# A change to a kernel

A Trainium2 kernel in raw Bass. Each change is traced through the code before it is run; then its result is given, and at the end why.

## The inputs

From the reference program:

~~~python
kernel_name = 'mk_lm_tower_d1_tok_ids2048_r4_aa84c8'
~~~

The reference program's inputs, by name, type and shape:

~~~text
x: int32 [8, 1024]
L0_tok_frequencies: float32 [50257, 64]
L0_tok_phases: float32 [50257, 64]
L0_tok_amplitudes: float32 [50257, 64]
L0_tok_W_proj: float32 [512, 128]
L0_tok_b_proj: float32 [512]
L0_tok_token_bias: float32 [50257, 512]
L0_attn_q_w: float32 [512, 512]
L0_attn_q_b: float32 [512]
L0_attn_k_w: float32 [512, 512]
L0_attn_k_b: float32 [512]
L0_attn_v_w: float32 [512, 512]
L0_attn_v_b: float32 [512]
L0_attn_o_w: float32 [512, 512]
L0_attn_o_b: float32 [512]
L0_ffn_gate_w: float32 [32, 512]
L0_ffn_bias: float32 [32]
L0_ffn_w_gate: float32 [32, 256, 512]
L0_ffn_w_up: float32 [32, 256, 512]
L0_ffn_w_down: float32 [32, 512, 256]
L0_ffn_sg: float32 [256, 512]
L0_ffn_su: float32 [256, 512]
L0_ffn_sd: float32 [512, 256]
~~~

## The kernel

This version passes the check below. Parts that the changes do not touch are left out, as marked.

~~~python
from contextlib import ExitStack
import concourse.bass as bass
from concourse import mybir
F32 = mybir.dt.float32
BF16 = mybir.dt.bfloat16
I32 = mybir.dt.int32
U32 = mybir.dt.uint32
ALU = mybir.AluOpType
ACT = mybir.ActivationFunctionType
AXX = mybir.AxisListType.X
EXP_LN_TABLES = "natural_log_exp_and_others"
P = 128
NB, T = 8, 1024
D = 512
DC = D // P
NF = 64
H, HD = 16, 32
G = H * HD // P
HG = H // G
NT = T // P
E, TOPK, INNER, CAP = 32, 6, 256, 192
MC = INNER // P
HALF = T // 2
# ... lines 24 to 27 left out
NROW = NF * 3 + D
XROW = D + 1 + E
TOKENS = NB * T
SLOT_T = CAP // 2
NEG = -1e30
def wait_from_1(eng, sem, value):
    if isinstance(value, int) and value <= 0:
        return
    eng.wait_ge(sem, value)
# ... lines 37 to 41 left out
        self.eng, self.sem, self.before, self.n = eng, sem, before, 0
    def done(self, instruction):
        instruction.then_inc(self.sem, 1)
        self.n += 1
# ... lines 46 to 55 left out
def embed(nc, io, dram):
    with ExitStack() as ctx:
        def sb(name, shape, dt=F32):
            return ctx.enter_context(nc.sbuf_tensor("e_" + name, shape, dt))
        def sem(name):
            return ctx.enter_context(nc.semaphore("e_" + name))
        w_proj = sb("w_proj", [P, D])
# ... lines 63 to 68 stand in the diff
        empty_slots = sb("empty_slots", [SLOT_T, 2, XROW])
        spare = sb("spare", [SLOT_T, 2])
        index_all = sb("index_all", [P, NB * NT], I32)
        index = sb("index", [P, 2, NT], I32)
        rows = [sb(f"rows{p}", [P, NT, NROW]) for p in range(2)]
        theta = sb("theta", [P, NT, NF])
# ... lines 75 to 79 left out
        waves_t = sb("waves_t", [P, NT, P])
        hidden = [sb(f"hidden{p}", [P, NT, D]) for p in range(2)]
        stats = sb("stats", [P, NT, 6])
        moments = sb("moments", [P, NT, 2])
# ... lines 84 to 86 left out
        ps_wave = [ctx.enter_context(nc.psum_tensor(f"e_ps_wave{p}", [P, 512], F32)) for p in range(2)]
        ps_hid = [ctx.enter_context(nc.psum_tensor(f"e_ps_hid{p}", [P, 512], F32)) for p in range(2)]
        ps_tr = [ctx.enter_context(nc.psum_tensor(f"e_ps_tr{p}", [P, 512], F32)) for p in range(2)]
        consts_in = sem("consts_in")
        slots_set = sem("slots_set")
        slots_out = sem("slots_out")
# ... lines 93 to 99 stand in the diff
        wave_ps_full = sem("wave_ps_full")
        waves_t_done = sem("waves_t_done")
# ... lines 102 to 118 left out
        def _(sp):
# ... lines 120 to 127 left out
            with sp.Fori(0, NB // 2) as pair:
# ... lines 129 to 132 left out
                for p in range(2):
                    b = pair * 2 + p
                    sp.wait_ge(residual_done, NT * (b + 1))
                    sp.dma_start(dram["hidden"][b].rearrange("(t p) d -> p t d", p=P),
                                 hidden[p][:]).then_inc(hidden_out[p], 16)
                    sp.wait_ge(normed_t_done, NT * (b + 1) + TWO)
                    sp.dma_start(dram["normed_t"][b], normed_t[p][:]).then_inc(normed_out[p], 16)
            sp.dma_start(io["out"][TOKENS:TOKENS + CAP, :].rearrange("(j p) x -> p j x", p=SLOT_T),
                         empty_slots[:, :, 0:D]).then_inc(slots_out, 16)
            sp.wait_ge(slots_out, 16 * (E + 1))
            for p in range(2):
                sp.wait_ge(hidden_out[p], 16 * (NB // 2) + 16)
                sp.wait_ge(normed_out[p], 16 * (NB // 2) + 16)
        @block.gpsimd
# ... lines 147 to 152 stand in the diff
            nc.gpsimd.tensor_copy(empty_slots[:, :, D], spare[:]).then_inc(slots_set, 1)
            with pool.Fori(0, NB // 2) as pair:
                for p in range(2):
                    b = pair * 2 + p
                    pool.wait_ge(rows_free[p], pair + 1)
                    nc.gpsimd.tensor_copy(index[:, p, :], index_all[:, bass.ds(b * NT, NT)]).then_inc(index_done, 1)
                    wait_apart(pool, index_done, b + 1, passed)
                    for t in range(NT):
# ... lines 161 to 172 stand in the diff
                        pool.wait_ge(normed_done, NT * b + t + 1)
                        nc.gpsimd.tensor_tensor(hidden[p][:, t, :], hidden[p][:, t, :], b_out[:],
                                                ALU.add).then_inc(residual_done, 1)
        @block.vector
        def _(dve):
            for p in range(2):
                dve.sem_inc(rows_free[p], 1)
            dve.sem_inc(hidden_done, TWO)
            dve.wait_ge(consts_in, 16 * N_CONSTS)
            with dve.Fori(0, NB // 2) as pair:
                for p in range(2):
# ... lines 184 to 203 left out
                    nc.vector.scalar_tensor_tensor(angle_abs[:], angle[:], -1.0, angle[:], ALU.mult, ALU.max).then_inc(angles_done, 1)
                    dve.wait_ge(sines_done, 2 * b + 2)
                    dve.wait_ge(wave_ps_full, 2 * b + TWO)
# ... lines 207 to 213 stand in the diff
                        nc.vector.tensor_tensor(hidden[p][:, t, :], ps_hid[t % 2][:], rows[p][:, t, 3 * NF:NROW],
                                                ALU.add).then_inc(hidden_done, 1)
                        dve.wait_ge(hidden_done, NT * b + t + 1 + TWO)
                        chain.done(nc.vector.bn_stats(stats[:, t, :], hidden[p][:, t, :]))
                        chain.wait_apart(passed)
                        chain.done(nc.vector.bn_aggr(moments[:, t, :], stats[:, t, :]))
                    chain.wait()
                    nc.vector.tensor_copy(deviation[:], moments[:, :, 1]).then_inc(variance_done, 1)
                    dve.sem_inc(rows_free[p], 1)
# ... lines 223 to 231 left out
        def _(act):
            act.sem_inc(waves_t_done, 1)
            act.sem_inc(normed_t_done, TWO)
            with act.Fori(0, NB // 2) as pair:
                for p in range(2):
# ... lines 237 to 250 left out
                    for t in range(NT):
                        act.wait_ge(tr_ps_full, NT * b + t + 5)
                        nc.scalar.activation(normed_t[p][:, :, t * P:(t + 1) * P],
                                             ps_tr[t % 2][:].rearrange("p (c m) -> p c m", c=DC),
                                             ACT.Identity).then_inc(normed_t_done, 1)
        @block.tensor
        def _(pe):
            pe.sem_inc(tr_ps_full, 4)
# ... lines 259 to 264 stand in the diff
                    pe.wait_ge(waves_done, b + 1)
                    pe.wait_ge(waves_t_done, 2 * b + 1)
                    for t in range(NT):
                        mm = nc.tensor.transpose(ps_wave[t // 4][:, (t % 4) * P:(t % 4 + 1) * P], waves[:, t, :], ident[:])
                        if t % 4 == 3:
                            mm.then_inc(wave_ps_full, 1)
# ... lines 271 to 277 stand in the diff
                        pe.wait_ge(normed_t_done, NT * b + t + 1)
                        for c in range(DC):
                            mm = nc.tensor.transpose(ps_tr[t % 2][:, c * P:(c + 1) * P],
                                                     normed[:, t % 4, c * P:(c + 1) * P], ident[:])
                        mm.then_inc(tr_ps_full, 1)
ITEMS = [(half, j, h) for half in range(2) for j in range(NT * (half + 1) // 2) for h in range(HG)]
N_ITEMS = len(ITEMS)
HALF_ITEMS = HG * NT // 2
LAG = 3
# ... lines 287 to 292 stand in the diff
N_ROW_USES = len(ROWS) + 2
PROJECTIONS = [("q", 0), ("k", 0), ("q", 1), ("k", 1), ("v", 0), ("v", 1)]
N_PROJ = len(PROJECTIONS)
QUARTERS = 4
Q_SLOTS = 11
def plan(step_projects, tail):
# ... lines 299 to 311 left out
    if step_projects:
        first = 2 if tail else 0
# ... lines 314 to 322 left out
def attend(nc, io, dram):
    with ExitStack() as ctx:
        def sb(name, shape, dt=F32):
            return ctx.enter_context(nc.sbuf_tensor("a_" + name, shape, dt))
        def ps(name):
            return ctx.enter_context(nc.psum_tensor("a_" + name, [P, 512], F32))
        def sem(name):
            return ctx.enter_context(nc.semaphore("a_" + name))
# ... lines 331 to 337 left out
        ident, ident_b = sb("ident", [P, P]), sb("ident_b", [P, P], BF16)
# ... lines 339 to 342 left out
        token = sb("token", [P, 2])
# ... lines 344 to 350 left out
        attn_t = sb("attn_t", [P, G, T])
        exact = [sb(f"exact{p}", [P, HALF]) for p in range(2)]
        rest = sb("rest", [P, HALF])
        hi, mid, lo = ([sb(f"{n}{p}", [P, HALF], BF16) for p in range(2)] for n in ("hi", "mid", "lo"))
        row_max = sb("row_max", [P, NT, HG, 2])
        max_cols = sb("max_cols", [P, NT, P], BF16)
        max_rows = sb("max_rows", [P, T], BF16)
# ... lines 358 to 364 stand in the diff
        rstd, variance, square = sb("rstd", [P, 2]), sb("variance", [P, 2]), sb("square", [P, 2])
        gate_e = sb("gate_e", [P, 2 * P])
        inner_t = sb("inner_t", [P, MC, 2 * P])
        minus_abs, plus, soft_e, soft_w, soft_ln, soft, score, ranked, chosen = (
# ... lines 369 to 377 stand in the diff
        ps_rows = [ps(f"ps_rows{k}") for k in range(2)]
        ps_scores = [ps(f"ps_scores{k}") for k in range(2)]
        ps_attn, ps_sum = ps("ps_attn"), ps("ps_sum")
        ps_dense = [ps(f"ps_dense{k}") for k in range(2)]
        consts_in, consts_made = sem("consts_in"), sem("consts_made")
        normed_in = sem("normed_in")
        dense_full = [sem(f"dense_full{k}") for k in range(2)]
        dense_free = [sem(f"dense_free{k}") for k in range(2)]
        hi_done, rest_done, mid_done, lo_done = (sem(n) for n in ("hi_done", "rest_done", "mid_done", "lo_done"))
        q_parts_out, k_parts_out, stacks_in = sem("q_parts_out"), sem("k_parts_out"), sem("stacks_in")
        rows_full, rows_done, max_done, max_rows_in = (
# ... lines 389 to 395 stand in the diff
        var_done, rstd_log, rstd_guessed, normed_done = (
# ... lines 397 to 400 left out
        counted, placed, scattered, rows_free = (sem(n) for n in ("counted", "placed", "scattered", "rows_free"))
# ... lines 402 to 414 left out
        def dense_before(s, tails, n):
            return N_PROJ // 2 * (s + 1) + PER_QUARTER * QUARTERS // 2 * tails + n // 2
        def shape(n):
            half, j, h = ITEMS[n]
# ... lines 419 to 428 left out
        def number_of(uses, kind, arg):
            return next(n for slot in uses for k, a, n in slot if (k, a) == (kind, arg))
        block = ctx.enter_context(nc.Block())
        @block.sync
        def _(sp):
# ... lines 434 to 443 left out
            def write_parts(s, p, k):
                cols = slice(k // 2 * HALF, (k // 2 + 1) * HALF)
# ... lines 446 to 451 left out
            def read_stacks(s, p, k):
                cols = slice(k // 2 * HALF, (k // 2 + 1) * HALF)
# ... lines 454 to 492 left out
            def step(s, g, p, b=None, last=False, tail_b=None):
                uses = plan(not last, tail_b is not None)
                if tail_b is not None:
                    for j in range(2):
                        load_hidden(tail_b, 0, j)
                if not last:
                    stacks(s + 1, 1 - p)
                if g == 2 and b is not None:
                    sp.wait_ge(dense_full[1], dense_before(s, b, 0) + N_PROJ // 2)
                    load_normed(b + 1)
                if tail_b is not None:
                    for q in range(QUARTERS - 1):
                        tail(s, tail_b, q, uses)
                if not last:
                    move_maxima(s + 1, 1 - p)
                if tail_b is not None:
                    tail(s, tail_b, QUARTERS - 1, uses)
# ... lines 510 to 519 left out
            for j in range(2):
                load_hidden(NB - 1, 0, j)
            for q in range(QUARTERS):
                tail(FINAL - 1, NB - 1, q, plan(False, True))
            for j in range(2):
                sp.wait_ge(out_stored[j], FREE + 16 * QUARTERS * NB)
            sp.wait_ge(scattered, SCATTERS * QUARTERS * NB)
# ... lines 527 to 533 stand in the diff
            nc.gpsimd.memset(row_max[:], NEG)
            nc.gpsimd.memset(counts[:], 0.0).then_inc(consts_made, 1)
# ... lines 536 to 542 left out
            def scatter(b, q):
                wait_apart(pool, placed, QUARTERS * b + q + 1, passed)
# ... lines 545 to 552 stand in the diff
                uses = plan(not last, tail_b is not None)
                for n in range(N_ITEMS):
                    for kind, arg, _ in uses[n]:
# ... lines 556 to 562 stand in the diff
            with pool.Fori(0, NB - 1) as b:
                for g in (1, 2, 3):
                    step(b * G + g)
                step(b * G + G, tail_b=b)
            for g in (1, 2, 3):
# ... lines 568 to 573 stand in the diff
            act.wait_ge(consts_in, 16 * N_CONSTS)
            nc.scalar.mul(q_b[:], q_b[:], SCALE).then_inc(consts_made, 1)
            act.wait_ge(consts_made, N_MADE)
            def take_projection(s, g, k, bank, before):
                wait_from_1(act, rest_done, 4 * s + k - 1)
                act.wait_ge(dense_full[bank], before + 1)
                bias, scale = (q_b, SCALE) if k % 2 == 0 else (k_b, 1.0)
                nc.scalar.activation(exact[k % 2][:], ps_dense[bank][:], ACT.Identity, bias=bias[:, g:g + 1],
                                     scale=scale).then_inc(dense_free[bank], 1)
            def soften(s, n):
                width = shape(n)[4]
                wait_from_1(act, attn_added, N_ITEMS * s + n - N_PROBS + 1)
# ... lines 586 to 591 stand in the diff
                act.wait_ge(rstd_log, x + 1)
                nc.scalar.activation(rstd[:], rstd[:], ACT.Exp, scale=-0.5).then_inc(rstd_guessed, 1)
            def take_turned(j, bank, before):
                act.wait_ge(dense_full[bank], before + 1)
                nc.scalar.activation(rows_t[:, :, j * P:(j + 1) * P],
                                     ps_dense[bank][:].rearrange("p (c m) -> p c m", c=DC),
                                     ACT.Identity).then_inc(dense_free[bank], 1)
            def soften_gate(x, m, bank, before):
                wait_from_1(act, inner_done, MC * x + m)
                act.wait_ge(dense_full[bank], before + 1)
                nc.scalar.activation(gate_e[:], ps_dense[bank][:, 0:2 * P], ACT.Exp, scale=-1.0).then_inc(gate_e_done, 1)
# ... lines 603 to 612 left out
            def dense(s, g, tails, slot, tail_b):
                for kind, arg, n in slot:
# ... lines 615 to 624 left out
                    elif kind == "turn":
                        take_turned(j, bank, before)
                    elif kind == "route":
                        soft_plus(x)
                    elif kind == "up":
# ... lines 630 to 649 stand in the diff
        def _(dve):
            dve.wait_ge(consts_in, 16 * N_CONSTS)
            nc.vector.tensor_copy(ident_b[:], ident[:])
            nc.vector.tensor_copy(before_b[:], before_f)
            nc.vector.tensor_scalar(mask_b[:], before_f, NEG, None, ALU.mult)
# ... lines 655 to 683 left out
            def maxima(s):
                dve.wait_ge(rows_done, N_ROW_USES * s + len(ROWS))
                cols = max_cols[:].rearrange("p i (h d) -> p i h d", d=HD)[:, :, :, 0]
                nc.vector.tensor_tensor(cols, row_max[:, :, :, 0], row_max[:, :, :, 1], ALU.max).then_inc(max_done, 1)
                wait_from_1(dve, max_rows_in, 16 * HG * s)
# ... lines 689 to 702 stand in the diff
                nc.vector.tensor_tensor(hidden[j][:], ps_dense[bank][:], hidden[j][:], ALU.add).then_inc(dense_free[bank], 1)
                dve.wait_ge(dense_free[bank], before + 1)
                chain.done(nc.vector.bn_stats(stats[:, j, :], hidden[j][:]))
                chain.wait_apart(passed)
                chain.done(nc.vector.bn_aggr(moments[:, j, :], stats[:, j, :]))
# ... lines 708 to 714 stand in the diff
                chain.done(nc.vector.tensor_tensor(square[:], square[:], variance[:], ALU.mult))
                chain.wait()
                chain.done(nc.vector.tensor_scalar(square[:], square[:], -0.5, 1.5, ALU.mult, ALU.add))
                chain.wait()
                chain.done(nc.vector.tensor_tensor(rstd[:], rstd[:], square[:], ALU.mult))
# ... lines 720 to 726 stand in the diff
                dve.wait_ge(dense_full[bank], before + 1)
                chain.done(nc.vector.tensor_scalar(plus[:], logits, 0.0, None, ALU.max))
# ... lines 729 to 747 left out
            def choose(x, chain):
# ... lines 749 to 775 left out
                for j in range(2):
                    chain.done(nc.vector.tensor_copy(counts_b[:, j, :], counts[:]))
                    chain.wait()
                    instruction = nc.vector.tensor_tensor(counts[:], counts[:], chosen[:, j, :], ALU.add)
                    if j == 0:
                        chain.done(instruction)
# ... lines 782 to 788 stand in the diff
                                        ALU.mult).then_inc(dense_free[bank], 1)
                chain.done(nc.vector.tensor_tensor(chosen[:], chosen[:], score[:], ALU.mult))
                chain.wait()
                chain.done(nc.vector.tensor_reduce(total[:], chosen[:], AXX, ALU.add))
                dve.wait_ge(dense_free[bank], before + 1)
                chain.done(nc.vector.tensor_reduce(place[:], at_top[:], AXX, ALU.add))
                chain.wait()
                chain.done(nc.vector.reciprocal(total_inv[:], total[:]))
                chain.done(nc.vector.tensor_scalar(over[:], place[:], float(CAP), float(E * CAP), ALU.is_ge, ALU.mult))
                chain.done(nc.vector.scalar_tensor_tensor(place[:], top_f[:, :, 0:TOPK], float(CAP), place[:],
# ... lines 799 to 811 stand in the diff
                chain.done(nc.vector.tensor_scalar(gate_e[:], gate_e[:], 1.0, None, ALU.add))
                chain.wait()
                chain.done(nc.vector.reciprocal(gate_e[:], gate_e[:]))
                chain.wait()
                chain.done(nc.vector.tensor_tensor(gate_e[:], g, gate_e[:], ALU.mult))
                chain.wait()
                nc.vector.tensor_tensor(gate_e[:], u, gate_e[:], ALU.mult).then_inc(dense_free[bank], 1)
# ... lines 819 to 823 left out
            def dense(s, g, p, tails, slot, tail_b, chains):
                for kind, arg, n in slot:
# ... lines 826 to 845 left out
                        if j == 1:
                            choose(x, chain)
# ... lines 848 to 859 stand in the diff
                for n in range(N_ITEMS):
# ... lines 861 to 875 stand in the diff
                        maxima(s + 1)
            for k, (kind, half) in enumerate(PROJECTIONS):
                if kind == "v":
                    take_values(0, 0, 0, half, k % 2, k // 2)
# ... lines 880 to 884 left out
            step(0, 0, 0, 0, first=True)
            with dve.Fori(0, NB - 1) as b:
                for g in (1, 2, 3):
                    step(b * G + g, g, g % 2, b)
# ... lines 889 to 895 stand in the diff
                dense(FINAL - 1, 0, 0, NB - 1, slot, NB - 1, chains)
        @block.tensor
        def _(pe):
            pe.wait_ge(consts_in, 16 * N_CONSTS)
            pe.wait_ge(consts_made, N_MADE)
            def project(s, g, kind, half, bank, before):
                wait_from_1(pe, dense_free[bank], before)
                w = {"q": q_w, "k": k_w, "v": v_w}[kind]
                if kind == "v":
                    for t in range(NT // 2):
                        tile = half * NT // 2 + t
                        for c in range(DC):
                            mm = nc.tensor.matmul(ps_dense[bank][:, t * P:(t + 1) * P], normed_t[:, c, tile * P:(tile + 1) * P],
                                                  w[:, c, g * P:(g + 1) * P], start=(c == 0), stop=(c == DC - 1))
                else:
                    for c in range(DC):
                        mm = nc.tensor.matmul(ps_dense[bank][:], w[:, c, g * P:(g + 1) * P],
# ... lines 913 to 922 left out
            def turn_maxima(s):
                pe.wait_ge(max_done, s + 1)
                for k in range(2):
                    pe.wait_ge(rows_done, N_ROW_USES * s + len(ROWS) + k - 1)
                    for i in range(NT // 2):
                        mm = nc.tensor.matmul(ps_rows[k][:, i * P:(i + 1) * P], max_cols[:, k * NT // 2 + i, :],
                                              ident_b[:], start=True, stop=True)
                    mm.then_inc(rows_full, 1)
            def scores(s, p, n):
                half, j, h, i0, width = shape(n)
                if n == 0:
                    pe.wait_ge(max_rows_in, 16 * HG * (s + 1))
                wait_from_1(pe, exp_done, N_ITEMS * s + n - 1)
# ... lines 936 to 941 left out
            def attend_item(s, p, n, tails):
                half, j, h, i0, width = shape(n)
                if n == 0:
# ... lines 945 to 951 stand in the diff
                last_j = (half + 1) * NT // 2 - 1
                nc.tensor.matmul(ps_attn[heads, at], values[p][:, j, heads], probs[n % N_PROBS][:, 0:width],
                                 start=(j == 0), stop=(j == last_j))
                nc.tensor.matmul(ps_sum[heads, at], ones[:], probs[n % N_PROBS][:, 0:width],
                                 start=(j == 0), stop=(j == last_j)).then_inc(attn_added, 1)
            def out_project(b, q, j, bank, before):
                wait_from_1(pe, dense_free[bank], before)
                pe.wait_ge(heads_done, 2 * G * b + 2 * G - (1 if q < QUARTERS // 2 else 0))
                tile = 2 * q + j
                for g in range(G):
# ... lines 962 to 972 stand in the diff
                for j in range(2):
                    for c in range(DC):
                        mm = nc.tensor.matmul(ps_dense[bank][:, j * E:(j + 1) * E], rows_t[:, c, j * P:(j + 1) * P],
                                              router_w[:, c, :], start=(c == 0), stop=(c == DC - 1))
                mm.then_inc(dense_full[bank], 1)
            def up(m, bank, before):
                wait_from_1(pe, dense_free[bank], before)
                for k, w in enumerate((sg, su)):
                    for c in range(DC):
                        mm = nc.tensor.matmul(ps_dense[bank][:, k * 2 * P:(k + 1) * 2 * P], w[:, c, m * P:(m + 1) * P],
                                              rows_t[:, c, :], start=(c == 0), stop=(c == DC - 1))
                mm.then_inc(dense_full[bank], 1)
            def down(x, j, bank, before):
                wait_from_1(pe, dense_free[bank], before)
                pe.wait_ge(inner_done, MC * (x + 1))
                for m in range(MC):
                    mm = nc.tensor.matmul(ps_dense[bank][:], inner_t[:, m, j * P:(j + 1) * P], sd[:, m, :],
                                          start=(m == 0), stop=(m == MC - 1))
                mm.then_inc(dense_full[bank], 1)
            def count_earlier(x, bank, before):
# ... lines 993 to 996 left out
                nc.tensor.matmul(ps_dense[bank][:, 0:2 * E], ones_b[:], counts_b[:].rearrange("p j e -> p (j e)"),
                                 start=False, stop=True).then_inc(dense_full[bank], 1)
            def dense(s, g, tails, uses, slot, tail_b):
                for kind, arg, n in slot:
# ... lines 1001 to 1005 left out
                    x = tail_b * QUARTERS + q
# ... lines 1007 to 1013 stand in the diff
                            pe.wait_ge(dense_free[n_turn % 2], dense_before(s, tails, n_turn) + 1)
# ... lines 1015 to 1017 left out
                    elif kind == "down":
# ... lines 1019 to 1021 left out
            def step(s, g, p, tails, first=False, last=False, tail_b=None, b_next=None):
                uses = plan(not last, tail_b is not None)
                for n in range(N_ITEMS):
                    scores(s, p, n)
                    if not last:
                        for k in row_items(n):
                            row_scores(s + 1, 1 - p, k)
                    if n >= LAG:
                        attend_item(s, p, n - LAG, tails)
                    elif not first:
                        attend_item(s - 1, 1 - p, N_ITEMS + n - LAG, tails)
                    if b_next is not None and n == 0:
                        pe.wait_ge(normed_in, 16 * (b_next + 1))
                    dense(s, (g + 1) % G, tails, uses, uses[n], tail_b)
                    if n == MAX_SLOT and not last:
                        turn_maxima(s + 1)
# ... lines 1038 to 1052 left out
            uses = plan(False, True)
            for slot in uses:
                dense(FINAL - 1, 0, NB - 1, uses, slot, NB - 1)
def experts(nc, io, dram):
    with ExitStack() as ctx:
        def sb(name, shape, dt=F32):
            return ctx.enter_context(nc.sbuf_tensor("x_" + name, shape, dt))
        def sem(name):
            return ctx.enter_context(nc.semaphore("x_" + name))
        ident = sb("ident", [P, P])
        w_gate, w_up = ([sb(f"{n}{p}", [P, DC, INNER]) for p in range(2)] for n in ("w_gate", "w_up"))
        w_down = [sb(f"w_down{p}", [P, MC, D]) for p in range(2)]
        rows = [sb(f"rows{p}", [SLOT_T, 2, XROW]) for p in range(2)]
# ... lines 1066 to 1071 left out
        ps_turn, ps_up, ps_y = ([ctx.enter_context(nc.psum_tensor(f"x_{n}{k}", [P, 512], F32)) for k in range(2)]
                                for n in ("ps_turn", "ps_up", "ps_y"))
        ident_in = sem("ident_in")
        rows_in, up_in, down_in = ([sem(f"{n}{p}") for p in range(2)] for n in ("rows_in", "up_in", "down_in"))
        turn_full, rows_t_done, up_full, gate_e_done = (
            sem(n) for n in ("turn_full", "rows_t_done", "up_full", "gate_e_done"))
        gate_step, inner_done, marks_done, down_full, y_done, added = (
# ... lines 1079 to 1107 left out
        def _(pe):
            def turn(e, pair, p):
                pe.wait_ge(rows_in[p], 16 * (pair + 1))
                for j in range(2):
                    wait_from_1(pe, rows_t_done, 2 * (e - 1) + j + 1)
                    for c in range(DC):
                        mm = nc.tensor.transpose(ps_turn[j][:, c * SLOT_T:(c + 1) * SLOT_T],
                                                 rows[p][:, j, c * P:(c + 1) * P], ident[0:SLOT_T, 0:SLOT_T])
                    mm.then_inc(turn_full, 1)
            def expert(pair, p, last=False):
# ... lines 1118 to 1120 left out
                for m in range(MC):
                    wait_from_1(pe, inner_done, MC * (e - 1) + m + 1)
                    for k, w in enumerate((w_gate[p], w_up[p])):
                        for c in range(DC):
# ... lines 1125 to 1132 stand in the diff
                    wait_from_1(pe, y_done, 2 * (e - 1) + j + 1)
                    for m in range(MC):
                        mm = nc.tensor.matmul(ps_y[j][0:SLOT_T, :], inner_t[p][:, m, j * SLOT_T:(j + 1) * SLOT_T],
                                              w_down[p][:, m, :], start=(m == 0), stop=(m == MC - 1))
                    mm.then_inc(down_full, 1)
# ... lines 1138 to 1143 stand in the diff
            def take_turned(e, p):
                for j in range(2):
                    act.wait_ge(turn_full, 2 * e + j + 1)
                    nc.scalar.activation(rows_t[p][:, :, j * SLOT_T:(j + 1) * SLOT_T],
                                         ps_turn[j][:, 0:DC * SLOT_T].rearrange("p (c m) -> p c m", c=DC),
                                         ACT.Identity).then_inc(rows_t_done, 1)
# ... lines 1150 to 1159 left out
        def _(dve):
# ... lines 1161 to 1165 left out
            def expert(pair, p, last=False):
                e = pair * 2 + p
                chain = Chain(dve, gate_step, 3 * MC * e)
                for m in range(MC):
                    g, u = ps_up[m][:, 0:CAP], ps_up[m][:, CAP:2 * CAP]
                    dve.wait_ge(gate_e_done, MC * e + m + 1)
                    chain.done(nc.vector.tensor_scalar(gate_e[m][:], gate_e[m][:], 1.0, None, ALU.add))
                    chain.wait()
                    chain.done(nc.vector.reciprocal(gate_e[m][:], gate_e[m][:]))
                    chain.wait()
# ... lines 1176 to 1190 stand in the diff
                e = pair * 2 + p
                for j in range(2):
                    wait_apart(pool, y_done, 2 * e + j + 1, passed)
                    wait_apart(pool, added, 16 * (2 * e + j), passed)
                    nc.gpsimd.indirect_dma_start(
                        io["out"], bass.IndirectOffsetOnAxis(ap=index[p][:, j:j + 1], axis=0), y[p][:, j, :],
                        None, compute_op=ALU.add).then_inc(added, 16)
            for_experts(pool, add)
            pool.wait_ge(added, 32 * E)
def build(nc, io):
    dram = {
        "hidden": nc.dram_tensor("d_hidden", (NB, T, D), F32, kind="Internal").ap(),
        "normed_t": nc.dram_tensor("d_normed_t", (NB, P, DC, T), F32, kind="Internal").ap(),
        "slots": nc.dram_tensor("d_slots", (E, CAP, XROW), F32, kind="Internal").ap(),
        "q_parts": nc.dram_tensor("d_q_parts", (2, HG, 3, HD, T), BF16, kind="Internal").ap(),
        "k_parts": nc.dram_tensor("d_k_parts", (2, HG, 4, HD, T), BF16, kind="Internal").ap(),
# ... lines 1207 to 1210 left out
def layout(inputs):
    import numpy as np
    a = {k: np.asarray(v) for k, v in inputs.items()}
    def rows(v):
# ... lines 1215 to 1262 left out
~~~

## The check

Each version is built for the chip and then run in the instruction-level simulator with its race detector on. The run must end, and the outputs must be finite and agree with the reference within bounds. A version can fail by a data race, a semaphore race, a deadlock, NaN or inf, wrong values, a read of memory that it has not written, or a refusal by the build. The simulator fills memory that was never written with NaN and refuses most reads of bytes that still belong to an earlier tile. The race detector takes semaphore waits and drains, with what follows from them, as order. Queue order serves between TensorE's matmuls and transposes, except in the row-tile case below; on another engine it does not order a compute instruction's write after an earlier compute instruction's read, whatever the distance. It also counts as data races, when nothing orders them, two engines on one PSUM bank and 32-partition quadrant, reads included; two matmuls from different row tiles of one tiling mode into one bank and quadrant; and two Pool instructions in which different Q7 cores both read or both write the same 16 partitions, the cores being counted from each operand's start partition. A wait on an engine's compute instruction covers its earlier compute instructions. Most reads of SBUF or PSUM bytes last written under another tensor's name are refused, padding included.

## Change 1, to the kernel above

~~~diff
--- before.py
+++ after.py
@@ -63,6 +63,7 @@
         ident = sb("ident", [P, P])
         b_proj = sb("b_proj", [P, D])
         b_out = sb("b_out", [P, D])
+        one_row = sb("one_row", [1, P])
         position = sb("position", [P, NT])
         half_pi = sb("half_pi", [P, 1])
         eps = sb("eps", [P, 1])
@@ -93,7 +94,6 @@
         index_done = sem("index_done")
         rows_in = [sem(f"rows_in{p}") for p in range(2)]
         rows_free = [sem(f"rows_free{p}") for p in range(2)]
-        bias_added = sem("bias_added")
         angles_done = sem("angles_done")
         sines_done = sem("sines_done")
         waves_done = sem("waves_done")
@@ -147,6 +147,7 @@
         def _(pool):
             nc.gpsimd.memset(half_pi[:], TWO_PI / 4)
             nc.gpsimd.memset(eps[:], EPS)
+            nc.gpsimd.memset(one_row[:], 1.0)
             nc.gpsimd.memset(empty_slots[:], 0.0).then_inc(slots_set, 1)
             pool.wait_ge(consts_in, 16 * N_CONSTS)
             pool.wait_ge(slots_set, 1)
@@ -161,12 +162,6 @@
                         nc.gpsimd.indirect_dma_start(
                             rows[p][:, t, :], None, io["table"],
                             bass.IndirectOffsetOnAxis(ap=index[:, p, t:t + 1], axis=0)).then_inc(rows_in[p], 16)
-                for p in range(2):
-                    b = pair * 2 + p
-                    pool.wait_ge(rows_in[p], 16 * NT * (pair + 1))
-                    nc.gpsimd.tensor_tensor(rows[p][:, :, 3 * NF:NROW], rows[p][:, :, 3 * NF:NROW],
-                                            b_proj[:].unsqueeze(1).broadcast_to((P, NT, D)),
-                                            ALU.add).then_inc(bias_added, 1)
                 for p in range(2):
                     b = pair * 2 + p
                     for t in range(NT):
@@ -207,7 +202,6 @@
                     nc.vector.tensor_tensor(waves[:, :, 0:NF], sines[:, :, 0, :], amp, ALU.mult)
                     nc.vector.tensor_tensor(waves[:, :, NF:2 * NF], sines[:, :, 1, :], amp,
                                             ALU.mult).then_inc(waves_done, 1)
-                    dve.wait_ge(bias_added, b + 1)
                     dve.wait_ge(hidden_out[p], 16 * pair + 16)
                     for t in range(NT):
                         dve.wait_ge(hid_ps_full, NT * b + t + 2)
@@ -259,6 +253,7 @@
             pe.sem_inc(wave_ps_full, TWO)
             pe.sem_inc(hid_ps_full, 1)
             pe.wait_ge(consts_in, 16 * N_CONSTS)
+            pe.wait_ge(slots_set, 1)
             with pe.Fori(0, NB // 2) as pair:
                 for p in range(2):
                     b = pair * 2 + p
@@ -271,7 +266,8 @@
                     for t in range(NT):
                         pe.wait_ge(waves_t_done, 2 * b + t // 4 + 2)
                         pe.wait_ge(hidden_done, NT * b + t + 1)
-                        nc.tensor.matmul(ps_hid[t % 2][:], waves_t[:, t, :], w_proj[:], start=True,
+                        nc.tensor.matmul(ps_hid[t % 2][:], waves_t[:, t, :], w_proj[:], start=True, stop=False)
+                        nc.tensor.matmul(ps_hid[t % 2][:], one_row[:], b_proj[0:1, :], start=False,
                                          stop=True).then_inc(hid_ps_full, 1)
                     for t in range(NT):
                         pe.wait_ge(normed_done, NT * b + t + 1)
@@ -287,6 +283,7 @@
 FINAL = G * NB
 SOFT_LEAST = 2.0 ** -62
 N_PROBS = 3
+PIECES = HALF // P
 ROWS = [(i, h, c) for i in range(NT) for h in range(HG) for c in range(1 + (i >= NT // 2))]
 ROWS_FROM, ROWS_TO = 16, 42
 MAX_SLOT = 44
@@ -358,7 +355,7 @@
         unused = sb("unused", [P, 2, HALF], BF16)
         sum_inv = sb("sum_inv", [P, HALF])
         hidden = [sb(f"hidden{j}", [P, D]) for j in range(2)]
-        rows = sb("rows", [P, 2, XROW])
+        rows = [sb(f"rows{p}", [P, 2, XROW]) for p in range(2)]
         rows_t = sb("rows_t", [P, DC, 2 * P])
         stats = sb("stats", [P, 2, 6])
         moments = sb("moments", [P, 2, 2])
@@ -369,9 +366,9 @@
             sb(n, [P, 2, E]) for n in ("minus_abs", "plus", "soft_e", "soft_w", "soft_ln", "soft", "score",
                                        "ranked", "chosen"))
         top, top_at, top_f = sb("top", [P, 2, 8]), sb("top_at", [P, 2, 8], U32), sb("top_f", [P, 2, 8])
-        is_top, at_top = sb("is_top", [P, 2, TOPK, E]), sb("at_top", [P, 2, TOPK, E])
+        is_top, at_top = sb("is_top", [P, 2, TOPK, E], BF16), sb("at_top", [P, 2, TOPK, E])
         place, over = sb("place", [P, 2, TOPK]), sb("over", [P, 2, TOPK])
-        place_i = sb("place_i", [P, 2, TOPK], I32)
+        place_i = [sb(f"place_i{p}", [P, 2, TOPK], I32) for p in range(2)]
         total, total_inv = sb("total", [P, 2]), sb("total_inv", [P, 2])
         chosen_b, counts_b = sb("chosen_b", [P, 2, E], BF16), sb("counts_b", [P, 2, E], BF16)
         counts = sb("counts", [P, E])
@@ -389,7 +386,7 @@
             sem(n) for n in ("rows_full", "rows_done", "max_done", "max_rows_in"))
         scores_full, exp_done, attn_added = (
             sem(n) for n in ("scores_full", "exp_done", "attn_added"))
-        sums_inverted, heads_done = sem("sums_inverted"), sem("heads_done")
+        heads_taken, sums_inverted, heads_done = sem("heads_taken"), sem("sums_inverted"), sem("heads_done")
         hidden_in = [sem(f"hidden_in{j}") for j in range(2)]
         out_stored = [sem(f"out_stored{j}") for j in range(2)]
         tail_step = sem("tail_step")
@@ -527,7 +524,7 @@
         @block.gpsimd
         def _(pool):
             slot_rows = dram["slots"].rearrange("e c x -> (e c) x")
-            pool.sem_inc(rows_free, 1)
+            pool.sem_inc(rows_free, 2)
             nc.gpsimd.memset(ones[:], 1.0)
             nc.gpsimd.memset(ones_b[:], 1.0)
             nc.gpsimd.memset(max_cols[:], 0.0)
@@ -545,8 +542,9 @@
                 for j in range(2):
                     for k in range(TOPK):
                         nc.gpsimd.indirect_dma_start(
-                            slot_rows, bass.IndirectOffsetOnAxis(ap=place_i[:, j, k:k + 1], axis=0), rows[:, j, :],
+                            slot_rows, bass.IndirectOffsetOnAxis(ap=place_i[q % 2][:, j, k:k + 1], axis=0), rows[q % 2][:, j, :],
                             None, bounds_check=E * CAP - 1, oob_is_err=False).then_inc(scattered, 16)
+            def scatter_through(b, q):
                 pool.wait_ge(scattered, SCATTERS * (QUARTERS * b + q + 1))
                 pool.sem_inc(rows_free, 1)
             def step(s, last=False, tail_b=None):
@@ -556,7 +554,12 @@
                         if kind in ("q", "k"):
                             split(s + 1, 2 * arg + (kind == "k"))
                     if tail_b is not None and n > 0 and n % Q_SLOTS == 0:
-                        scatter(tail_b, n // Q_SLOTS - 1)
+                        q = n // Q_SLOTS - 1
+                        if q > 0:
+                            scatter_through(tail_b, q - 1)
+                        scatter(tail_b, q)
+                if tail_b is not None:
+                    scatter_through(tail_b, QUARTERS - 1)
             for k in range(4):
                 split(0, k)
             step(0)
@@ -568,6 +571,7 @@
                 step((NB - 1) * G + g, last=(g == G - 1))
             for q in range(QUARTERS):
                 scatter(NB - 1, q)
+                scatter_through(NB - 1, q)
         @block.scalar
         def _(act):
             act.preload_act_table_set(EXP_LN_TABLES)
@@ -586,6 +590,14 @@
                 act.wait_ge(scores_full, N_ITEMS * s + n + 1)
                 nc.scalar.activation(probs[n % N_PROBS][:, 0:width], ps_scores[n % 2][:, 0:width],
                                      ACT.Exp).then_inc(exp_done, 1)
+            def take_heads(s, g, half, items, waits=()):
+                wait_from_1(act, heads_done, 2 * s + half)
+                for semaphore, value in waits:
+                    act.wait_ge(semaphore, value)
+                act.wait_ge(attn_added, items)
+                nc.scalar.activation(sum_inv[:], ps_sum[:], ACT.Identity)
+                nc.scalar.activation(attn_t[:, g, half * HALF:(half + 1) * HALF], ps_attn[:],
+                                     ACT.Identity).then_inc(heads_taken, 1)
             def guess_rstd(x):
                 act.wait_ge(var_done, x + 1)
                 nc.scalar.activation(rstd[:], variance[:], ACT.Ln).then_inc(rstd_log, 1)
@@ -630,20 +642,30 @@
                         soften_gate(x, j, bank, before)
                         if j == 0:
                             guess_root(x)
-            def step(s, g, tails, last=False, tail_b=None):
+            def step(s, g, tails, first=False, last=False, tail_b=None):
                 uses = plan(not last, tail_b is not None)
                 for n in range(N_ITEMS):
                     soften(s, n)
+                    if n == LAG - 1 and not first:
+                        waits = [(dense_full[k], dense_before(s, tails, 0)) for k in range(2)] if g == 1 else ()
+                        take_heads(s - 1, (g - 1) % G, 1, N_ITEMS * s, waits)
+                    if n == HALF_ITEMS + LAG - 1:
+                        waits = ()
+                        if tail_b is not None:
+                            n_out = number_of(uses, "out", (1, 1))
+                            waits = [(dense_full[n_out % 2], dense_before(s, tails, n_out) + 1)]
+                        take_heads(s, g, 0, N_ITEMS * s + HALF_ITEMS, waits)
                     dense(s, (g + 1) % G, tails, uses[n], tail_b)
             for k, (kind, half) in enumerate(PROJECTIONS[:4]):
                 take_projection(0, 0, 2 * half + (kind == "k"), k % 2, k // 2)
-            step(0, 0, 0)
+            step(0, 0, 0, first=True)
             with act.Fori(0, NB - 1) as b:
                 for g in (1, 2, 3):
                     step(b * G + g, g, b)
                 step(b * G + G, 0, b, tail_b=b)
             for g in (1, 2, 3):
                 step((NB - 1) * G + g, g, NB - 1, last=(g == G - 1))
+            take_heads(FINAL - 1, G - 1, 1, N_ITEMS * FINAL)
             for slot in plan(False, True):
                 dense(FINAL - 1, 0, NB - 1, slot, NB - 1)
         @block.vector
@@ -689,14 +711,15 @@
                 for k in range(2):
                     dve.wait_ge(rows_full, N_ROW_USES * s + len(ROWS) + k + 1)
                     nc.vector.tensor_copy(max_rows[:, k * HALF:(k + 1) * HALF], ps_rows[k][:]).then_inc(rows_done, 1)
-            def take_heads(s, g, half, items, waits=()):
-                dve.wait_ge(attn_added, items)
-                nc.vector.reciprocal(sum_inv[:], ps_sum[:]).then_inc(sums_inverted, 1)
-                dve.wait_ge(sums_inverted, 2 * s + half + 1)
-                for semaphore, value in waits:
-                    dve.wait_ge(semaphore, value)
-                nc.vector.tensor_tensor(attn_t[:, g, half * HALF:(half + 1) * HALF], ps_attn[:], sum_inv[:],
-                                        ALU.mult).then_inc(heads_done, 1)
+            def divide_heads(s, g, half, piece):
+                cols = slice(piece * P, (piece + 1) * P)
+                heads = attn_t[:, g, half * HALF + piece * P:half * HALF + (piece + 1) * P]
+                dve.wait_ge(heads_taken, 2 * s + half + 1)
+                nc.vector.reciprocal(sum_inv[:, cols], sum_inv[:, cols]).then_inc(sums_inverted, 1)
+                dve.wait_ge(sums_inverted, PIECES * (2 * s + half) + piece + 1)
+                instruction = nc.vector.tensor_tensor(heads, heads, sum_inv[:, cols], ALU.mult)
+                if piece == PIECES - 1:
+                    instruction.then_inc(heads_done, 1)
             def add_residual(x, j, bank, before, chain):
                 dve.wait_ge(hidden_in[j], 16 * (x + 1))
                 dve.wait_ge(dense_full[bank], before + 1)
@@ -708,7 +731,7 @@
                 if j == 1:
                     chain.wait()
                     nc.vector.tensor_scalar(variance[:], moments[:, :, 1], EPS, None, ALU.add).then_inc(var_done, 1)
-            def normalise(x, chain):
+            def normalise(x, x_rows, chain):
                 dve.wait_ge(rstd_guessed, x + 1)
                 chain.done(nc.vector.tensor_tensor(square[:], rstd[:], rstd[:], ALU.mult))
                 chain.wait()
@@ -720,7 +743,7 @@
                 chain.wait()
                 dve.wait_ge(rows_free, x + 1)
                 for j in range(2):
-                    nc.vector.tensor_scalar(rows[:, j, 0:D], hidden[j][:], moments[:, j, 0:1], rstd[:, j:j + 1],
+                    nc.vector.tensor_scalar(rows[x_rows][:, j, 0:D], hidden[j][:], moments[:, j, 0:1], rstd[:, j:j + 1],
                                             ALU.subtract, ALU.mult).then_inc(normed_done, 1)
             def soft_parts(x, bank, before, chain):
                 logits = ps_dense[bank][:, 0:2 * E].rearrange("p (j e) -> p j e", j=2)
@@ -782,7 +805,7 @@
                         chain.wait()
                     else:
                         instruction.then_inc(counted, 1)
-            def find_places(x, bank, before, chain):
+            def find_places(x, x_rows, bank, before, chain):
                 earlier = ps_dense[bank][:, 0:2 * E].rearrange("p (j e) -> p j e", j=2)
                 dve.wait_ge(dense_full[bank], before + 1)
                 nc.vector.tensor_tensor(at_top[:], is_top[:], earlier.unsqueeze(2).broadcast_to((P, 2, TOPK, E)),
@@ -799,13 +822,13 @@
                                                           ALU.mult, ALU.add))
                 chain.wait()
                 for j in range(2):
-                    chain.done(nc.vector.tensor_scalar(rows[:, j, D + 1:XROW], chosen[:, j, :], total_inv[:, j:j + 1],
+                    chain.done(nc.vector.tensor_scalar(rows[x_rows][:, j, D + 1:XROW], chosen[:, j, :], total_inv[:, j:j + 1],
                                                        ROUTED_SCALE, ALU.mult, ALU.mult))
-                chain.done(nc.vector.tensor_copy(rows[:, :, D], token[:]))
+                chain.done(nc.vector.tensor_copy(rows[x_rows][:, :, D], token[:]))
                 chain.done(nc.vector.tensor_tensor(place[:], place[:], over[:], ALU.add))
                 chain.wait()
                 nc.vector.tensor_scalar(token[:], token[:], float(2 * P), None, ALU.add)
-                nc.vector.tensor_copy(place_i[:], place[:]).then_inc(placed, 1)
+                nc.vector.tensor_copy(place_i[x_rows][:], place[:]).then_inc(placed, 1)
             def gate(x, m, bank, before, chain):
                 g, u = ps_dense[bank][:, 0:2 * P], ps_dense[bank][:, 2 * P:4 * P]
                 dve.wait_ge(gate_e_done, MC * x + m + 1)
@@ -848,12 +871,12 @@
                     elif kind == "down":
                         add_shared(j, bank, before)
                     elif kind == "place":
-                        find_places(x, bank, before, chain)
+                        find_places(x, q % 2, bank, before, chain)
                         assert chain.n == TAIL_STEPS, chain.n
             def tail_slot(n, tail_b, chains):
                 if tail_b is not None and n % Q_SLOTS == 2 and n // Q_SLOTS < QUARTERS:
                     q = n // Q_SLOTS
-                    normalise(tail_b * QUARTERS + q, chains[q])
+                    normalise(tail_b * QUARTERS + q, q % 2, chains[q])
             def step(s, g, p, tails, first=False, last=False, tail_b=None):
                 uses = plan(not last, tail_b is not None)
                 chains = {}
@@ -861,15 +884,10 @@
                     if not last:
                         for k in row_items(n):
                             row_maximum(s + 1, k)
-                    if n == LAG - 1 and not first:
-                        waits = [(dense_full[k], dense_before(s, tails, 0)) for k in range(2)] if g == 1 else ()
-                        take_heads(s - 1, (g - 1) % G, 1, N_ITEMS * s, waits)
-                    if n == HALF_ITEMS + LAG - 1:
-                        waits = ()
-                        if tail_b is not None:
-                            n_out = number_of(uses, "out", (1, 1))
-                            waits = [(dense_full[n_out % 2], dense_before(s, tails, n_out) + 1)]
-                        take_heads(s, g, 0, N_ITEMS * s + HALF_ITEMS, waits)
+                    if LAG <= n < LAG + PIECES and not first:
+                        divide_heads(s - 1, (g - 1) % G, 1, n - LAG)
+                    if HALF_ITEMS + LAG <= n < HALF_ITEMS + LAG + PIECES:
+                        divide_heads(s, g, 0, n - HALF_ITEMS - LAG)
                     tail_slot(n, tail_b, chains)
                     dense(s, (g + 1) % G, 1 - p, tails, uses[n], tail_b, chains)
                     if n == MAX_SLOT and not last:
@@ -889,7 +907,8 @@
                 step(b * G + G, 0, 0, b, tail_b=b)
             for g in (1, 2, 3):
                 step((NB - 1) * G + g, g, g % 2, NB - 1, last=(g == G - 1))
-            take_heads(FINAL - 1, G - 1, 1, N_ITEMS * FINAL)
+            for piece in range(PIECES):
+                divide_heads(FINAL - 1, G - 1, 1, piece)
             chains = {}
             for n, slot in enumerate(plan(False, True)):
                 tail_slot(n, NB - 1, chains)
@@ -945,7 +964,7 @@
                     for k in range(2):
                         wait_from_1(pe, dense_free[k], dense_before(s, tails, 0))
                 if n % HALF_ITEMS == 0 and n <= HALF_ITEMS:
-                    wait_from_1(pe, heads_done, 2 * s + half)
+                    wait_from_1(pe, heads_taken, 2 * s + half)
                 pe.wait_ge(exp_done, N_ITEMS * s + n + 1)
                 at = slice(i0 - half * HALF, i0 - half * HALF + width)
                 heads = slice(h * HD, (h + 1) * HD)
@@ -962,11 +981,11 @@
                     mm = nc.tensor.matmul(ps_dense[bank][:], attn_t[:, g, tile * P:(tile + 1) * P], o_w[:, g, :],
                                           start=(g == 0), stop=(g == G - 1))
                 mm.then_inc(dense_full[bank], 1)
-            def turn(x, j, bank, before):
+            def turn(x, x_rows, j, bank, before):
                 wait_from_1(pe, dense_free[bank], before)
                 pe.wait_ge(normed_done, 2 * x + j + 1)
                 for c in range(DC):
-                    mm = nc.tensor.transpose(ps_dense[bank][:, c * P:(c + 1) * P], rows[:, j, c * P:(c + 1) * P], ident[:])
+                    mm = nc.tensor.transpose(ps_dense[bank][:, c * P:(c + 1) * P], rows[x_rows][:, j, c * P:(c + 1) * P], ident[:])
                 mm.then_inc(dense_full[bank], 1)
             def route(bank, before):
                 wait_from_1(pe, dense_free[bank], before)
@@ -1007,7 +1026,7 @@
                     if kind == "out":
                         out_project(tail_b, q, j, bank, before)
                     elif kind == "turn":
-                        turn(x, j, bank, before)
+                        turn(x, q % 2, j, bank, before)
                     elif kind == "route":
                         for k in range(2):
                             n_turn = number_of(uses, "turn", (q, k))
@@ -1125,8 +1144,11 @@
                             mm = nc.tensor.matmul(ps_up[m][:, k * CAP:(k + 1) * CAP], w[:, c, m * P:(m + 1) * P],
                                                   rows_t[p][:, c, :], start=(c == 0), stop=(c == DC - 1))
                     mm.then_inc(up_full, 1)
+                if not (isinstance(pair, int) and pair == 0 and p == 0):
+                    down(e - 1, pair + p - 1, 1 - p)
                 if not last:
                     turn(e + 1, pair + p, 1 - p)
+            def down(e, pair, p):
                 pe.wait_ge(down_in[p], 16 * (pair + 1))
                 pe.wait_ge(inner_done, MC * (e + 1))
                 for j in range(2):
@@ -1138,6 +1160,7 @@
             pe.wait_ge(ident_in, 16)
             turn(0, 0, 0)
             for_experts(pe, expert)
+            down(E - 1, E // 2 - 1, 1)
         @block.scalar
         def _(act):
             act.preload_act_table_set(EXP_LN_TABLES)
@@ -1176,15 +1199,21 @@
                     chain.done(nc.vector.tensor_tensor(gate_e[m][:], g, gate_e[m][:], ALU.mult))
                     chain.wait()
                     nc.vector.tensor_tensor(inner_t[p][:, m, :], u, gate_e[m][:], ALU.mult).then_inc(inner_done, 1)
+                if not (isinstance(pair, int) and pair == 0 and p == 0):
+                    weigh(e - 1, 1 - p)
                 if not last:
                     take_marks(e + 1, pair + p, 1 - p)
+            def weigh(e, p):
                 dve.wait_ge(marks_done, e + 1)
+                if not (isinstance(e, int) and e < 2):
+                    dve.wait_ge(added, 32 * (e - 1))
                 for j in range(2):
                     dve.wait_ge(down_full, 2 * e + j + 1)
                     nc.vector.tensor_scalar(y[p][:, j, :], ps_y[j][0:SLOT_T, :], weight[p][:, j:j + 1], None,
                                             ALU.mult).then_inc(y_done, 1)
             take_marks(0, 0, 0)
             for_experts(dve, expert)
+            weigh(E - 1, 1)
         @block.gpsimd
         def _(pool):
             def add(pair, p, last=False):
~~~

### Trace

1. Diff in order.
- Embed: new `one_row` [1, P]; semaphore `bias_added`, the Pool add of `b_proj` into `rows` and its DVE wait are removed. PE waits `slots_set`, and a second matmul `one_row` x `b_proj[0:1, :]` goes into `ps_hid[t % 2]`.
- Attend buffers: `rows` and `place_i` become pairs indexed by `q % 2`, `rows_free` starts at 2, the scatter is split into `scatter` and `scatter_through`, and `is_top` becomes BF16.
- Attend heads: `take_heads` moves to ACT (PSUM to `sum_inv`, `attn_t`), DVE divides in four pieces, new semaphore `heads_taken`; PE waits on it in place of `heads_done`.
- Experts: PE `down` and DVE `weigh` run one expert later, with a new wait on `added`.

2. Is `one_row` written before PE reads it? Pool runs `memset(one_row[:], 1.0)` before `memset(empty_slots[:], 0.0).then_inc(slots_set, 1)`. PE has `pe.wait_ge(slots_set, 1)`, and a wait on an engine's compute instruction covers its earlier compute instructions. `b_proj` is a constant under `consts_in`, still waited by PE.

3. Is the extra matmul legal and right? Stationary [1,128], moving [1,512], both fp32 SBUF at partition 0; output [128,512] fp32 is one bank. The first has `start=True, stop=False`, the second `start=False`. The Trainium skill's PSUM page says a matmul without the first flag adds where the bit is set, and the first one set every column. Both write the bank in TensorE order. A K=1 operand at row 0 is not a second row tile of the same mode as a K=128 one, so the row-tile conflict does not apply. The increment sits on the second, so DVE's `hid_ps_full, NT * b + t + 2` sees the sum with bias.

4. Waits that went with the removed Pool block. It waited `rows_in[p]`, and thereby held the next `index[:, p, :]` copy until the gathers had read the index. Now the next copy has `pool.wait_ge(rows_free[p], pair + 1)`, raised by DVE after it has used `rows[p]`. DVE reads `rows` (for `amp` and the angles) before the hidden loop; its own `rows_in` wait falls in lines 184 to 203, which are left out. The old DVE read columns below `3 * NF` before `bias_added`, so the removed wait could not have covered those reads. The gather brings whole rows, so the later columns are covered by the same completion. `rows_free` then closes the index overwrite too.

5. `rows` pair. With `rows_free` starting at 2, `normalise(x)` waits x+1, so x-1 scatters must be through: quarters up to x-2, the last user of that parity (four quarters per batch keep parity equal to `q % 2`). x=0 and x=1 pass at once; x=2 waits 3, that is, quarter 0 through. `place_i[x_rows]` is written later in the same quarter and is covered by the same wait. PE's reads of `rows[x-2]` precede that quarter's later dense results, `placed` and the scatter, so they precede `rows_free` as well.

6. Does the scatter schedule stall or mix counts? N_ITEMS is 4·4 + 8·4 = 48. Pool at n=11: scatter 0; n=22: through 0, scatter 1; n=33: through 1, scatter 2; n=44: through 2, scatter 3; step end: through 3. `scatter_through` waits while only one quarter is in flight, so a full count means that quarter. DVE normalises q=2 at n=24, needing Pool's n=22 release, which needs only quarter 0's scatter; q=3 at n=35 needs the n=33 release. In the closing tail each scatter is followed by its through. No cycle appears.

7. ACT `take_heads`. Its two activations write `sum_inv` and `attn_t` after `attn_added >= items`; `heads_taken` on the second covers both. Trip s=0, half 0, n=26: `attn_added` 24, which PE reaches with item 23 at n=26; PE item 24 at n=27 waits `heads_taken` 1. Half 1 at n=2 of s=1: `attn_added` 48, item 47 at PE n=2; item 0 of s=1 at n=3 waits `heads_taken` 2. No PE write shares the banks with the ACT reads, since PE is held until both are done. The last call waits 48·FINAL.

8. Can ACT overwrite `sum_inv` while DVE still divides? `wait_from_1(act, heads_done, 2 * s + half)` requires the previous half's last multiply, whose increment covers the earlier pieces. DVE pieces for half 1 run at n=3..6 and for half 0 at n=27..30, before the next ACT takes at 26 and at 2. The reciprocal is separated from the multiply by `sums_inverted`: value 4·(2s+half)+piece+1, one increment per piece, consistent up to 256.

9. `attn_t` against out-projection reads. Half 0 of g=0 in a tail step waits for `out` (1,1); the first half 1 at g==1 waits for all dense work before the step. These waits moved to ACT unchanged, ahead of the write, and DVE follows through `heads_taken`. Could ACT's wait at n=26 block its own release? Quarter 1 is normalised at n=13, so its out-projections lie earlier, and ACT has served slots before 26. PE's `out_project` still waits `heads_done`, which follows division.

10. `is_top` in BF16: the multiply with PSUM `earlier` has one PSUM input and writes fp32 `at_top`. If its values are 0 and 1, BF16 is exact; the writer is in lines left out. No narrow accumulator output is added.

11. Experts, PE: up(e), down(e-1), turn(e+1). At e=1: `down(0, 0, 0)` waits `down_in[0]` 16 and `inner_done` 2; for pair=1, p=0: `down(1, 0, 1)` waits 16 and 4. After the loop `down(31, 15, 1)` waits 256 on `down_in[1]`. DVE writes `inner_t[p]` for e only after `weigh(e-2)` waited on that expert's `down_full`, so the deferred reader is covered. `ps_y` is held by `y_done` 2(e-1)+j+1.

12. Does deferral deadlock? DVE expert e: gates, weigh(e-1) needing PE down(e-1), which follows up(e) and needs inner(e-1). Of DVE's counts, PE up(e) waits for inner(e-1) only. The loads by SP are left out; releasing `w_down` of e after up(e+1) needs only buffers two experts apart. `y[p]` is rewritten after `added >= 32 * (e - 1)`, that is, adds through e-2. At e=1 with a register this value would be 0, which is met at once.

13. `weight[p]` and the index: `take_marks(e+1)` still follows `weigh(e-1)` on DVE as before; whether it waits for adds of e-1 is in lines left out, and that relation between the two is unchanged by the reordering. `weigh(e-1)` reads marks made one DVE expert earlier, behind `marks_done >= e`.

14. Space: attend grows by about 4360 + 48 - 768 = 3640 bytes a partition, embed by 512; the total cannot be formed. Semaphores net to no growth over the two.

15. No fault was found in the printed lines. The riskiest new access is ACT's overwrite of `sum_inv` and `attn_t` while DVE divides in place; `wait_from_1(act, heads_done, 2 * s + half)` closes it. Remaining doubt lies with the unseen loads and `take_marks`. The forecast is a pass.

Verdict before the run: it passes the check (chance of passing: 80 in 100).

### Result

The version passed the check.

## Why change 1 passed

A near version failed with a data race:

~~~text
RaceCondition: Single-core race (core 0)
WRITE(a_place_i) without proper synchronization with prior op READ(a_place_i) that updates a_scattered to 16, but this WRITE only waited on a_scattered >= 0.
Prior Instruction I-2023 :  PL DMACopy out=[dt.float32@d_slots_set:[[545, 6144], [1, 545]]] in=[dt.float32@a_rows0_set:[[1090, 128], [1, 545]], dt.int32@a_place_i_set:[[12, 128], [1, 1]], R[Pool_val_6143_2021]] queue=qPoolDynamic mode=Copy oob_is_err=False cce_op=AluOpType.bypass single_packet=False ant_dge_precooked=False  update:S[a_scattered]+=16
[cut]
~~~

From that version to this one:

~~~diff
--- before.py
+++ after.py
@@ -369,5 +369,5 @@
         is_top, at_top = sb("is_top", [P, 2, TOPK, E], BF16), sb("at_top", [P, 2, TOPK, E])
         place, over = sb("place", [P, 2, TOPK]), sb("over", [P, 2, TOPK])
-        place_i = sb("place_i", [P, 2, TOPK], I32)
+        place_i = [sb(f"place_i{p}", [P, 2, TOPK], I32) for p in range(2)]
         total, total_inv = sb("total", [P, 2]), sb("total_inv", [P, 2])
         chosen_b, counts_b = sb("chosen_b", [P, 2, E], BF16), sb("counts_b", [P, 2, E], BF16)
@@ -543,5 +543,5 @@
                     for k in range(TOPK):
                         nc.gpsimd.indirect_dma_start(
-                            slot_rows, bass.IndirectOffsetOnAxis(ap=place_i[:, j, k:k + 1], axis=0), rows[q % 2][:, j, :],
+                            slot_rows, bass.IndirectOffsetOnAxis(ap=place_i[q % 2][:, j, k:k + 1], axis=0), rows[q % 2][:, j, :],
                             None, bounds_check=E * CAP - 1, oob_is_err=False).then_inc(scattered, 16)
             def scatter_through(b, q):
@@ -829,5 +829,5 @@
                 chain.wait()
                 nc.vector.tensor_scalar(token[:], token[:], float(2 * P), None, ALU.add)
-                nc.vector.tensor_copy(place_i[:], place[:]).then_inc(placed, 1)
+                nc.vector.tensor_copy(place_i[x_rows][:], place[:]).then_inc(placed, 1)
             def gate(x, m, bank, before, chain):
                 g, u = ps_dense[bank][:, 0:2 * P], ps_dense[bank][:, 2 * P:4 * P]
~~~

The change could most easily have broken where DVE prepares one quarter while the previous quarter's scatter DMAs still run. `pool.sem_inc(rows_free, 2)` lets `normalise(x)` pass `dve.wait_ge(rows_free, x + 1)` once the quarters up to x-2 are through, so the scatter of x-1 may be in flight for the whole of quarter x. Those DMAs read both the rows and the offsets. Everything they read that DVE rewrites for x must therefore lie in another buffer.

The passing version has this: `rows[x_rows]` and `place_i[x_rows]`, with `q % 2` on both sides. The buffer of x was last read by the scatter of x-2, which `scatter_through` waited out before raising `rows_free`.

The near version paired `rows` but kept a single `place_i`. Its DVE `tensor_copy(place_i[:], place[:])` for a quarter had only the x-2 release behind it. The message names that pair: a WRITE of `a_place_i` against the READ by the `DMACopy` I-2023, whose source is `a_rows0_set` with offsets from `a_place_i_set`, the write having waited only on `a_scattered >= 0`. In the kernel before the change, `rows_free` started at 1, so the whole preceding scatter was through first and one buffer sufficed. The rule comes from the message together with the code; the skill's DMA page likewise gives the completion semaphore as a DMA's ordering.

On a chip. No chip run of this version is shown, and a pass in the simulator leaves that open.

The trace in hindsight. Step 5 decided it: it treated `rows` and `place_i` as one pair under `rows_free` and counted x-2, and the single `place_i` under that count is exactly the near version's fault.

Steps 7, 8 and 9 are false in their numbers for half 0. `HALF_ITEMS = HG * NT // 2` is 16, not 24, so for s=0 ACT takes half 0 at n=18 on `attn_added` 16 (item 15), PE's item 16 follows at n=19, and DVE divides at n=19..22. Their arguments hold with these numbers: quarter 1 is normalised at n=13, so its out-projections still lie before ACT's n=18.

Step 13 is false in "marks made one DVE expert earlier": `weigh(e - 1, 1 - p)` runs in DVE's expert e, and the marks of e-1 were taken in expert e-2, two earlier. The value `marks_done >= e` is right.

Steps 4, 10, 12 and 13 rested partly on left-out lines (DVE's `rows_in` wait, the writer of `is_top`, SP's loads, `take_marks`); step 14 formed no total. The pass settles all of these for the check, including space.

To carry over. When a release count is raised so that a producer runs one round ahead of in-flight indirect DMAs, check that every operand those DMAs read, the offsets as well as the data, has its own copy per round.
